# A change to a kernel

A Trainium2 kernel in raw Bass. Each change is traced through the code before it is run; then its result is given, and at the end why.

## The inputs

From the reference program:

~~~python
kernel_name = 'mk_gnn_preln_d4_gnn_r32_5a5eee'
~~~

The reference program's inputs, by name, type and shape:

~~~text
x: float32 [50000, 128]
src: int32 [50000]
dst: int32 [50000]
edge_weight: float32 [50000]
L0_gnn_W1: float32 [128, 128]
L0_gnn_b1: float32 [128]
L0_gnn_W2: float32 [128, 128]
L0_gnn_b2: float32 [128]
L1_gnn_W: float32 [128, 256]
L1_gnn_b: float32 [128]
L2_gnn_W_self1: float32 [128, 256]
L2_gnn_W_neigh1: float32 [128, 256]
L2_gnn_b1: float32 [256]
L2_gnn_W_self2: float32 [256, 128]
L2_gnn_W_neigh2: float32 [256, 128]
L2_gnn_b2: float32 [128]
L3_gnn_We1: float32 [257, 128]
L3_gnn_be1: float32 [128]
L3_gnn_We2: float32 [128, 128]
L3_gnn_be2: float32 [128]
L3_gnn_Wu1: float32 [256, 128]
L3_gnn_bu1: float32 [128]
L3_gnn_Wu2: float32 [128, 128]
L3_gnn_bu2: float32 [128]
L3_gnn_gamma: float32 [128]
L3_gnn_beta: float32 [128]
~~~

## The kernel

This version passes the check below. Parts that the changes do not touch are left out, as marked.

~~~python
from contextlib import ExitStack
import concourse.bass as bass
from concourse import mybir
F32 = mybir.dt.float32
F16 = mybir.dt.float16
BF16 = mybir.dt.bfloat16
I32 = mybir.dt.int32
ALU = mybir.AluOpType
ACT = mybir.ActivationFunctionType
ds = bass.ds
P = 128
NODES = 50000
EDGES = 50000
BLOCKS = 392
TILES = 392
NP = BLOCKS * P
# ... lines 17 to 26 left out
BC = BLOCKS // Q4
GROUPS = BLOCKS // Q4
TURNS = GROUPS // 2
# ... lines 30 to 34 left out
STRIPES = GROUPS - 1
REST = (NODES - FULL * W4) // Q4
EPS = 1e-5
LEADE = 7
assert STEPS % US == 0 and WINS == GROUPS and TILES == GC * GROUPS and FULL == GROUPS - 1 and NODES % Q4 == 0
class Chain:
# ... lines 41 to 58 left out
        return self.i, self.per, self.done - self.first * self.per + self.k - less
    def after(self, mark):
        if not isinstance(mark, int):
            mark = mark[0] * mark[1] + mark[2]
        self.eng.wait_ge(self.sem, mark)
# ... lines 64 to 89 stand in the diff
            return ctx.enter_context(nc.sbuf_tensor(name, shape, dt))
        def tmp(name, shape, dt=F32):
            return early.enter_context(nc.sbuf_tensor(name, shape, dt))
        def sem(name):
            return ctx.enter_context(nc.semaphore(name))
# ... lines 95 to 99 left out
        tabs = [dram("table_a", [NP, P]), dram("table_b", [NP, P])]
        pairs = dram("table_pairs", [2 * NP, P])
        states = {d: dram(f"state{d}", [GROUPS, P, W4]) for d in (1, 2, 3, 4, 5)}
        own_d = dram("own_products", [GROUPS, P, 2 * W4])
        h5_d = dram("h5_turned", [GROUPS, P, W4])
        e_d = dram("messages", [(TILES + US) * P, P])
# ... lines 106 to 114 left out
        def q(t):
            return t.rearrange("p (j d) -> p j d", j=Q4)
        def four(t):
            return t[:, :].rearrange("p (o d) -> p o d", o=1).broadcast_to([P, Q4, P])
# ... lines 119 to 127 left out
        tab_w = sb("tab_w", [1, GROUPS + 6], I32); tab_s = sb("tab_s", [1, GROUPS], I32); tab_t0 = sb("tab_t0", [1, WINS + 2], I32)
        six = [sb(f"six{k}", [P, 8 * GC], I32) for k in range(2)]
        dix = [sb(f"dix{k}", [P, 8 * GC], I32) for k in range(2)]
        SX = sb("SX", [P, 2, W4]); w2, b2bc = (SX[:, 0, k * P:(k + 1) * P] for k in range(2)); wlT = sb("wlT", [P, 2, P])
# ... lines 132 to 134 left out
        we1 = sb("we1", [P, 2, P])
# ... lines 136 to 140 left out
        sb2bc = sb("sb2bc", [P, P]); be1bc = sb("be1bc", [P, P]); bu2bc = sb("bu2bc", [P, P])
        XZ = sb("XZ", [P, 4, W4]); XB = XZ[:, 0:2, :]; Z = XZ[:, 2:4, :]; HO = sb("HO", [P, 2, W4]); HT = sb("HT", [P, 2, W4])
        MS = HO[:, :, :].rearrange("p b (j d) -> p (b j) d", j=Q4)
        T12 = sb("T12", [P, 2, 2, W4]); T1 = T12[:, :, 0, :]; T2 = T12[:, :, 1, :]; src2T = sb("src2T", [P, TILES], I32)
# ... lines 145 to 189 left out
        H = sb("H", [P, 2, 2, W4])
# ... lines 191 to 217 left out
        s_var = sem("variances_made"); s_sd = sem("deviations_made"); s_pre = sem("rows_prepared"); s_ho = sem("rows_normed"); s_tr = sem("rows_turned"); s_ht = sem("turned_copied")
        s_mm = sem("products_made"); s_t1 = sem("table_copied"); s_t2 = sem("state_added")
        s_mma = sem("hidden_products"); s_hid = sem("hidden_made"); s_fin = sem("output_made")
        s_row = sem("rows_scaled")
        s_es = sem("edges_summed"); s_gl = sem("messages_made")
        in_ = pair("rows_loaded"); late = pair("late_loaded")
        st = pair("table_stored"); sv = pair("state_stored"); sh = pair("turned_stored")
        est = pair("messages_stored"); etl = pair("messages_loaded")
        ONE = {"pre": [1, 1, 1, 1, 0, 1, 1], "var": [1, 0, 1, 1, 0, 1, 1], "sd": [1, 0, 1, 1, 0, 1, 1], "ho": [1, 1, 1, 1, 0, 1, 0], "tr": [1, 1, 1, 1, 0, 1, 1], "ht": [1] * 7,
               "mm": [1, 1, 1, 0, 1, 1, 1], "t1": [1, 1, 1, 0, 1, 1, 0], "t2": [0, 0, 1, 0, 1, 1, 0],
               "row": [0, 0, 1, 1, 0, 1, 0], "mma": [0, 0, 0, 0, 1, 0, 1], "hid": [0, 0, 0, 0, 1, 0, 1]}
        TURN = {"in": [16, 16, 16, 16, 32, 16, 32], "late": [0, 0, 0, 0, 16, 0, 16], "st": [16] * 7,
                "sv": [0, 16, 16, 16, 16, 16, 0], "sh": [0, 0, 0, 16, 0, 16, 0]}
        def at(d, w):
            return GROUPS * sum(ONE[w][:d])
# ... lines 233 to 237 left out
        def settled(eng, d):
            for what, sems in (("st", st), ("sv", sv), ("sh", sh)):
# ... lines 240 to 242 left out
        def entries(eng, table, n, most):
            return [nc.s_assert_within(v, 0, most, skip_runtime_bounds_check_because=why) for v in
                    nc.values_load_multi_w_load_instructions(table, engines=[eng.engine], min_val=0, max_val=most,
# ... lines 246 to 254 left out
        def Z4(i, b):
            k = i % 2
            return H[:, :, :, :].rearrange("p k b d -> p (k b d)")[:, ds(k * (2 * W4) + b * W4, W4)]
# ... lines 258 to 272 left out
        def _(sp):
# ... lines 274 to 285 left out
            def load0(i, b):
                g = 2 * i + b
                need(sp, s_ho, g - 3)
                stand(sp)
                need(sp, s_var, g - 1)
# ... lines 291 to 295 left out
            def store0(i, b):
                sp.wait_ge(s_t1, 2 * i + b + 1)
                stand(sp)
                sp.dma_start(rows(tabs[0], 2 * i + b), T1[:, b, :]).then_inc(st[b], 16)
            def spot(g, most):
                return entries(sp, tab_s[0:1, ds(g, 1)], 1, most * W4)[0]
# ... lines 302 to 305 left out
            staggered(sp, [(1, load0), (9, store0)])
# ... lines 307 to 310 left out
            def placed(d, table, buf, ready, done):
                def do(i, b):
                    g = 2 * i + b
                    sp.wait_ge(ready[0], g + (at(d, ready[1]) + 1))
                    stand(sp)
                    sp.dma_start(node_rows(table, spot(g, FULL)), buf[:, b, :]).then_inc(done[b], 16)
                return do
            def whole_rows(d, table, buf, ready, done):
                def do(i, b):
                    g = 2 * i + b
                    sp.wait_ge(ready[0], g + (at(d, ready[1]) + 1))
                    stand(sp)
                    sp.dma_start(table[g], Z4(i, b) if buf is H else buf[:, b, :]).then_inc(done[b], 16)
                return do
            def loaded(d, table, buf, free, done):
                def do(i, b):
                    g = 2 * i + b
                    need(sp, free[0], g + (at(d, free[1]) - 1))
                    stand(sp)
                    sp.dma_start(buf[:, b, :] if len(buf.shape) == 3 else buf[:, b, 0, :], table[g]).then_inc(done[b], 16)
                return do
# ... lines 332 to 334 left out
            def load1(i, b):
# ... lines 336 to 338 left out
                if isinstance(g, int) and g == FULL:
                    sp.dma_start(XB[0:REST, b, :], rest(1)).then_inc(in_[b], 16)
                    return
                sp.dma_start(XB[:, b, :], striped(a["x"], spot(g, FULL - 1))).then_inc(in_[b], 16)
            def store1(i, b):
# ... lines 344 to 352 stand in the diff
                sp.wait_ge(s_oa, g + 1)
                stand(sp)
                sp.wait_ge(s_ob, g + 1)
                stand(sp)
                sp.dma_start(own_d[g], both(b)).then_inc(sh[b], 16)
            def load_own(i, b):
                g = 2 * i + b
                need(sp, s_as, g - 1)
# ... lines 361 to 368 stand in the diff
                stand(sp)
                sp.wait_ge(s_t2, g + (at(5, "t2") + 1))
                stand(sp)
                sp.dma_start(node_rows(pairs.rearrange("(n k) d -> n (k d)", k=2), spot(g, FULL)), both(b)).then_inc(st[b], 16)
            kept(3, "sv", sv)
            kept(3, "sh", sh)
            sp.wait_ge(s_rst, 16)
            def scales4(i, b):
                g = 2 * i + b
# ... lines 378 to 388 stand in the diff
            sp.wait_ge(s_dr, 16)
            sp.wait_ge(win_done, 5 * WINS)
            sp.dma_start(tab_p[:, :, :], steps_d[:, :, :]).then_inc(s_steps, 16)
            def store_edges(i, b):
# ... lines 393 to 396 left out
            def load_edges(i, b):
# ... lines 398 to 408 left out
            def late6(i, b):
                g = 2 * i + b
                need(sp, s_fin, g - 1)
                stand(sp)
                sp.dma_start(XB[:, b, :], states[5][g]).then_inc(late[b], 16)
            def load6(i, b):
# ... lines 415 to 417 left out
                sp.dma_start(H[:, b, 0, :], h5_d[g]).then_inc(in_[b], 16)
                sp.dma_start(RB[b], deg_row.rearrange("(g j) p -> g (j p)", j=Q4)[ds(g, 1), :]).then_inc(in_[b], 16)
            def store6(i, b):
                g = 2 * i + b
                sp.wait_ge(s_fin, g + 1)
                stand(sp)
                if isinstance(g, int) and g == FULL:
# ... lines 425 to 431 stand in the diff
        def _(pool):
            nc.gpsimd.memset(src_o[:], PAD_NODE).then_inc(s_pad, 1)
            nc.gpsimd.memset(dst_o[:], PAD_NODE).then_inc(s_pad, 1)
            nc.gpsimd.memset(ew_o[:], 0.0).then_inc(s_pad, 1)
# ... lines 436 to 467 left out
            def lists(turn, h, both):
                col = turn * (16 * GC) + h * (8 * GC)
                n = 8 * GC if not isinstance(turn, int) or turn < GROUPS // 16 else (GROUPS % 16) * GC
# ... lines 471 to 474 left out
            def phase(ph, table):
                for k in range(2):
                    pool.wait_ge(st[k], turns(ph + 1, "st"))
# ... lines 478 to 504 left out
                whole = GROUPS // 16
# ... lines 506 to 534 left out
                for c in range(GROUPS % 16):
                    once(whole, c)
                arrived(GROUPS % 16, whole)
                copied[0] += 2 * whole + 1
            pool.wait_ge(s_er, Q4)
            for ph in range(6):
                phase(ph, pairs if ph == 5 else tabs[ph % 2])
        @block.scalar
        def _(act):
            def copy(dst_, src_):
                return nc.scalar.activation(dst_, src_, ACT.Copy)
            def normed(d, src_):
                def do(i, b):
                    g = 2 * i + b
                    act.wait_ge(s_pre, g + (at(d, "pre") + 1))
                    need(act, s_tr, g + (at(d, "tr") - 1))
                    if d == 3:
                        need(act, st[b], turns(3, "st", i))
                    for j in range(Q4):
                        cell = q(rows_of(i, b) if d == 0 else Z4(i, b) if d in (2, 3, 5) else src_[:, b, :])[:, j, :]
                        if d == 0:
                            last = nc.scalar.activation(q(HO[:, b, :])[:, j, :], cell, ACT.Relu, bias=bix[:, ds(g * Q4 + j, 1)], scale=scx[:, ds(g * Q4 + j, 1)])
                        elif d == 1:
                            last = nc.scalar.activation(q(HO[:, b, :])[:, j, :], cell, ACT.Relu, bias=0.0, scale=nsr[:, ds(g * Q4 + j, 1)])
                        else:
                            last = nc.scalar.activation(q(HO[:, b, :])[:, j, :], cell, ACT.Relu, bias=BI[:, b, j:j + 1], scale=SC[:, b, j:j + 1])
                    last.then_inc(s_ho, 1)
                return do
            def deviations(d, free):
                def do(i, b):
                    g = 2 * i + b
                    act.wait_ge(s_var, g + (at(d, "var") + 1))
                    need(act, free[0], g + free[1] - 1)
                    nc.scalar.activation(SD[:, b, :], MV[:, b, :, 1], ACT.Sqrt, bias=epsc[:, 0:1]).then_inc(s_sd, 1)
                return do
            def turned(d):
                def do(i, b):
                    g = 2 * i + b
                    act.wait_ge(s_tr, g + (at(d, "tr") + 1))
                    if d == 6:
                        need(act, s_mma, g + (at(d, "mma") - 1))
                    elif d != 3:
                        need(act, s_mm, g + (at(d, "mm") - 1))
                    if d == 3:
                        need(act, s_own, g - 1)
                    if d == 5:
                        need(act, sh[b], turns(d, "sh", i))
                    copy(HT[:, b, :], ps[3] if d == 0 else pt).then_inc(s_ht, 1)
                return do
            def turned_stored(d, table):
                def do(i, b):
                    g = 2 * i + b
                    act.wait_ge(s_ht, g + (at(d, "ht") + 1))
                    act.dma_start(table[g], HT[:, b, :]).then_inc(sh[b], 16)
                return do
            def product(d):
                def do(i, b):
                    g = 2 * i + b
                    act.wait_ge(s_mm, g + (at(d, "mm") + 1))
                    need(act, st[b], turns(d, "st", i))
                    from_ = [q(ps[6 + b] if d == 0 else ps[5 + b])] if d < 2 else half_of(d, b, 0)
                    for part, bank in zip(parts_of(d, b, 0), from_):
                        last = copy(part, bank)
                    last.then_inc(s_t1, 1)
                return do
            def sums(ph):
                def do(i, b):
                    w = 2 * i + b
                    spot = entries(act, tab_a[0:1, ds(w, 1), :].rearrange("o w k -> o (w k)"), 4, AGR * W4)
                    spot[0:2] = [nc.s_assert_within(x, 0, 3 * W4, skip_runtime_bounds_check_because=why) for x in spot[0:2]]
                    act.wait_ge(win_done, w + (WINS * ph + 1))
                    used = {2: "var", 3: "var", 4: "ht", 5: "var"}.get(ph + 1, "pre")
                    need(act, {"var": s_var, "ht": s_ht, "pre": s_pre}[used], w + (at(ph + 1, used) - 2))
                    need(act, ev_act, w + WINS * ph)
                    copy(AG[:, ds(spot[2], W4)], banks[:, ds(spot[0], W4)]).then_inc(ev_first, 1)
                    copy(AG[:, ds(spot[3], W4)], banks[:, ds(spot[1], W4)]).then_inc(ev_act, 1)
                return do
# ... lines 612 to 619 left out
            loads = [
                (w1[:, :], a["L0_gnn_W1"]), (w2[:, :], a["L0_gnn_W2"]), (wl[:, :], a["L1_gnn_W"]),
# ... lines 622 to 624 left out
                (we1[:, :, :], a["L3_gnn_We1"][0:2 * P].rearrange("(h p) n -> p h n", h=2)),
# ... lines 626 to 629 left out
                (sb2bc[:, :], bc(a["L2_gnn_b2"])), (be1bc[:, :], bc(a["L3_gnn_be1"])), (bu2bc[:, :], bc(a["L3_gnn_bu2"])),
# ... lines 631 to 641 left out
            staggered(act, [(0, signs)])
            act.wait_ge(s_clamp, 1)
            for t in (nsrc, nsr, ndr):
                last = nc.scalar.activation(t[:, :], t[:, :], ACT.Sqrt)
            last.then_inc(s_pow, 1)
            staggered(act, [(3, deviations(0, (s_pre, at(0, "pre")))), (9, product(0)), (7, turned(0)), (5, normed(0, None))])
# ... lines 648 to 663 stand in the diff
                nc.scalar.activation(H[:, b, 0, :], H[:, b, 0, :], ACT.Relu, bias=b1col[:, 0:1])
                nc.scalar.activation(H[:, b, 1, :], H[:, b, 1, :], ACT.Relu, bias=b1col[:, 1:2]).then_inc(s_hid, 1)
            def step_tiles(i, b):
                w = 2 * i + b
                v = nc.values_load_multi_w_load_instructions(
                    tab_p[0:1, ds(w, 1), :].rearrange("o w k -> o (w k)"), engines=[act.engine], min_val=0, max_val=1 << 28,
                    skip_runtime_bounds_check_because=why)[1]
                rows_at = [nc.s_assert_within(x, 0, (RING - 1) * P, skip_runtime_bounds_check_because=why) for x in v[0:8]]
                act.wait_ge(tiles_ready, ((v[15] >> 16) & 511) + (TILES * 3 + 1))
                act.wait_ge(win_done, w + WINS * 3)
                for k in range(US):
# ... lines 675 to 683 stand in the diff
                nc.scalar.activation(ES[:, b, :], ES[:, b, :], ACT.Gelu).then_inc(s_gl, 1)
            def hidden6(i, b):
                g = 2 * i + b
                act.wait_ge(s_mma, g + (at(6, "mma") + 1))
                need(act, s_mm, g + (at(6, "mm") - 1))
                nc.scalar.activation(H[:, b, 1, :], ps[5], ACT.Gelu, bias=bu1col[:, 0:1]).then_inc(s_hid, 1)
            def copied6(i, b):
                g = 2 * i + b
                full_ = min(g + 2, WINS) if isinstance(g, int) else g + 2
                act.wait_ge(ev_act, full_ + WINS * 5)
# ... lines 694 to 700 stand in the diff
            pe.wait_ge(s_cv, 4)
            pe.wait_ge(s_w, 16 * (NLOADS - 1))
            for h in range(2):
                nc.tensor.transpose(ps[6][:, h * P:(h + 1) * P], wl[:, h * P:(h + 1) * P], ident[:, :])
# ... lines 705 to 721 left out
            staggered(pe, [(0, counted)])
# ... lines 723 to 733 left out
            for t, (k, src_) in enumerate(((6, deg), (7, dego))):
# ... lines 735 to 767 left out
            def turn_rows(d, src_):
                def do(i, b):
                    g = 2 * i + b
                    if d == 6:
                        pe.wait_ge(s_pre, g + (at(d, "pre") + 1))
                    else:
                        pe.wait_ge(s_ho, g + (at(d, "ho") + 1))
                    need(pe, s_ht, g + at(d, "ht"))
                    for j in range(Q4):
                        last = nc.tensor.transpose(q(ps[3] if d == 0 else pt)[:, j, :], q(src_[:, b, :])[:, j, :], ident[:, :])
                    last.then_inc(s_tr, 1)
                return do
            def products(d, w):
                def do(i, b):
                    g = 2 * i + b
                    pe.wait_ge(s_ht, g + (at(d, "ht") + 1))
                    need(pe, s_t1, g + at(d, "t1") - (1 if d < 2 else 0))
                    if d in (2, 5):
                        need(pe, s_t2, g + at(d, "t2"))
                    for j in range(Q4):
                        lhs = q(HT[:, b, :])[:, j, :]
                        if d < 2:
                            last = mm(q(ps[6 + b] if d == 0 else ps[5 + b])[:, j, :], lhs, w, start=True, stop=True)
                        else:
                            half = ps[5 + j // 2][:, (j % 2) * 2 * P:(j % 2 + 1) * 2 * P]
                            last = mm(half, lhs, w, start=True, stop=(d != 2), skip_group_check=(d == 2))
                            if d == 2:
                                last = mm(half[:, P:2 * P], ones3[:, :], lb3[:, :], start=False, stop=True, skip_group_check=True)
                    last.then_inc(s_mm, 1)
                return do
            staggered(pe, [(0, ranked), (8, products(0, w1[:, :])), (6, turn_rows(0, HO))])
            for n in range(3 * Q4):
                kind, c = divmod(n, Q4)
                pe.wait_ge(s_ge, n + 1)
                mm(ps[kind][:, 0:TABW[kind]], ones_h[0:BC, :], ge[:, c, 0:TABW[kind]], start=(c == 0), stop=(c == Q4 - 1)).then_inc(s_tabm, 1)
            pe.wait_ge(s_rr, GROUPS * CH + 2)
# ... lines 804 to 808 left out
            pe.wait_ge(s_t1, GROUPS)
            for c in range(Q4):
                pe.wait_ge(s_sel, 2 * c + 1)
                for h, (lo, hi) in enumerate(((0, 512), (512, STEPS))):
# ... lines 813 to 815 left out
                for h, (lo, hi) in enumerate(((0, 512), (512, STEPS))):
# ... lines 817 to 819 left out
            def walk(ph):
                if ph == 5:
                    pe.wait_ge(s_steps, 16)
                need(pe, ev_act, WINS * ph)
                need(pe, s_t1, at(ph + 1, "t1"))
                need(pe, s_t2, at(ph + 1, "t2"))
                for k in range(2):
                    mm(ps[k][:, 0:1], zero_h[:, 0:P], zero_h[:, 0:1], start=True, stop=False, skip_group_check=True)
                def do(i, b):
                    w = 2 * i + b
                    v = nc.values_load_multi_w_load_instructions(
                        tab_p[0:1, ds(w, 1), :].rearrange("o w k -> o (w k)"), engines=[pe.engine], min_val=0, max_val=1 << 28,
                        skip_runtime_bounds_check_because=why)[1]
                    rows_at = [nc.s_assert_within(x, 0, (RING - 1) * P if ph < 5 else (US - 1) * P, skip_runtime_bounds_check_because=why) for x in v[0:8]] if ph != 3 else None
                    sums_at = [nc.s_assert_within(x, 0, 15 * P, skip_runtime_bounds_check_because=why) for x in list(v[8:13]) + [x & 2047 for x in v[13:16]]]
                    fresh_at = [nc.s_assert_within(x >> 16, 0, 3 * W4, skip_runtime_bounds_check_because=why) for x in (v[14], v[13])]
                    need(pe, ev_act, w + (WINS * ph - 1))
                    mm(banks[:, ds(fresh_at[0], 1)], zero_h[:, 0:P], zero_h[:, 0:1], start=True, stop=False, skip_group_check=True)
                    pe.wait_ge(oh_ready, w + (WINS * ph + 1))
                    if ph == 3:
                        pe.wait_ge(s_ms, w + 1)
                    elif ph < 5:
                        pe.wait_ge(tiles_ready, ((v[15] >> 16) & 511) + (TILES * ph + 1))
                        source = M[:, :, :].rearrange("p t d -> p (t d)")
                    else:
                        pe.wait_ge(etl[b], i * 16 + 16)
                        source = M[:, (2 + b) * US:(3 + b) * US, :].rearrange("p t d -> p (t d)")
                    for k in range(US):
                        if k == US // 2:
                            need(pe, ev_first, w + WINS * ph)
                            mm(banks[:, ds(fresh_at[1], 1)], zero_h[:, 0:P], zero_h[:, 0:1], start=True, stop=False, skip_group_check=True)
                        if ph == 3:
                            last = mm(banks[:, ds(sums_at[k], P)], MS[:, k, :], OH[:, b * US + k, :],
                                      start=False, stop=False, skip_group_check=True)
                            continue
                        last = mm(banks[:, ds(sums_at[k], P)], OH[:, b * US + k, :], source[:, ds(rows_at[k], P)],
# ... lines 856 to 863 stand in the diff
                need(pe, s_oa, g)
                need(pe, s_ob, g)
# ... lines 866 to 872 stand in the diff
                need(pe, s_as, g)
                for h in range(2):
                    last = mm(ps[5 + h], wn1[:, h * P:(h + 1) * P], HT[:, b, :], start=True, stop=True)
                last.then_inc(s_mma, 1)
            def out4(i, b):
                g = 2 * i + b
                pe.wait_ge(s_hid, g + (at(4, "hid") + 1))
                need(pe, s_t1, g + at(4, "t1"))
                need(pe, s_t2, g + at(4, "t2"))
                for j in range(Q4):
                    half = ps[7 - 3 * (j // 2)][:, (j % 2) * 2 * P:(j % 2 + 1) * 2 * P]
# ... lines 884 to 891 stand in the diff
                pe.wait_ge(in_[b], turns(6, "in", i) + 32)
                need(pe, s_hid, g + at(6, "hid"))
                need(pe, s_var, g + (at(6, "var") - 1))
                for j in range(Q4):
                    mm(q(ps[6 + b])[:, j, :], q(H[:, b, 0, :])[:, j, :], ident[:, :], start=(j == 0), stop=False, skip_group_check=True)
                mm(ps[5], wu1[:, 0, :], H[:, b, 0, :], start=True, stop=False)
                mm(ps[5], wm[:, :], HT[:, b, :], start=False, stop=False)
                mm(ps[5], cm[:, :], RB[b], start=False, stop=True).then_inc(s_mma, 1)
            def out6(i, b):
                g = 2 * i + b
                pe.wait_ge(s_hid, g + (at(6, "hid") + 1))
# ... lines 903 to 909 stand in the diff
            chain = Chain(dve, link_v)
            link = chain.link
            v.memset(oh_bk[:], 0.0)
            v.memset(dhi[:, TILES:TILES + 1], 0.0)
# ... lines 914 to 951 left out
            for f, t in enumerate((src_o[:, :], dst_o[:, :], ew_o[:, :].bitcast(I32))):
# ... lines 953 to 959 left out
            v.tensor_copy(wlT[:, 0, :], ps[6][:, P:2 * P])
            v.tensor_copy(wlT[:, 1, :], ps[6][:, 0:P])
# ... lines 962 to 992 left out
            staggered(dve, [(0, hist)])
# ... lines 994 to 1065 left out
            def rank(k):
                def do(i, b):
                    g = 2 * i + b
                    c = b * CH + k
                    rank_onehot(g * CH + (k + 1), c + 1)
                    dve.wait_ge(s_rank, g * CH + (k + 1))
                    v.tensor_tensor_reduce(junk[:, c % 2, :], ps[4 + c % 2][:, 0:BLOCKS], oh_bk[:, c, :], 1.0, 0.0,
                                           ALU.mult, ALU.add, posf[:, c:c + 1]).then_inc(s_rr, 1)
                return do
            marks0 = {}
            def stats0(i, b):
# ... lines 1077 to 1079 left out
                marks0["stats"] = chain.mark(last)
            def variances0(i, b):
                chain.after(marks0["stats"])
# ... lines 1083 to 1085 left out
                last.then_inc(s_var, 1)
            def roots0(i, b):
                g = 2 * i + b
                dve.wait_ge(s_sd, g + 1)
                marks0["roots"] = chain.mark(v.reciprocal(scx[:, ds(g * Q4, Q4)], SD[:, b, :]))
            def scales0(i, b):
                g = 2 * i + b
                chain.after(marks0["roots"])
                marks0["scales"] = chain.mark(v.tensor_tensor(scx[:, ds(g * Q4, Q4)], scx[:, ds(g * Q4, Q4)], nsrc[:, ds(g * Q4, Q4)], ALU.mult))
            def offsets0(i, b):
                g = 2 * i + b
                chain.after(marks0["scales"])
                v.scalar_tensor_tensor(bix[:, ds(g * Q4, Q4)], MV[:, b, :, 0], -1.0, scx[:, ds(g * Q4, Q4)], ALU.mult, ALU.mult).then_inc(s_pre, 1)
# ... lines 1099 to 1104 left out
            staggered(dve, [(0, rank(0)), (4, roots0), (0, rank(1)), (4, scales0), (0, rank(2)), (4, offsets0), (2, stats0),
                            (0, rank(3)), (2, variances0), (0, placed_rows)], chain, 3)
            for n in range(3 * Q4):
                kind, c = divmod(n, Q4)
# ... lines 1109 to 1119 left out
            def sorted_fields(k):
                for c in range(Q4):
                    n = k * Q4 + c
                    part = slice(c * BC, (c + 1) * BC)
# ... lines 1124 to 1131 left out
                    if k == 0:
                        v.tensor_scalar(src2T[:, part], got, 2.0, None, ALU.mult)
                    v.tensor_copy((srcT, dstT, ewT)[k][:, part], got).then_inc(s_er, 1)
# ... lines 1135 to 1144 left out
            link(v.tensor_scalar(tab_w[:, 0:GROUPS], ls_i[:, :].rearrange("o (c t) -> o c t", t=GC)[:, :, GC - 1], 3, None, ALU.logical_shift_right))
# ... lines 1146 to 1191 left out
            def biased1(i, b):
                dve.wait_ge(in_[b], turns(1, "in", i) + 16)
                need(dve, sv[b], turns(1, "sv", i))
                v.tensor_tensor(q(T2[:, b, :]), q(XB[:, b, :]), four(b2bc), ALU.add).then_inc(s_x1, 1)
            def constants():
                for row, what in ((lanes_p, lane), (b1_p, b1bc)):
                    last = v.tensor_copy(row, what[:, :])
                link(last)
            def onehots(ph):
                def do(i, b):
                    w = 2 * i + b
                    need(dve, win_done, w + (WINS * ph - 1))
                    lanes = (lanes_p if ph in (0, 1, 2, 4) else lane[:, :]).rearrange("p (o d) -> p o d", o=1).broadcast_to([P, US, P])
                    ids = dstrel[:, ds(w * US, US)].rearrange("p (s o) -> p s o", o=1).broadcast_to([P, US, P])
                    v.tensor_tensor(OH[:, b * US:(b + 1) * US, :], lanes, ids, ALU.is_equal).then_inc(oh_ready, 1)
                return do
# ... lines 1208 to 1217 left out
            def pre1(i, b):
                g = 2 * i + b
                summed(0, g)
                need(dve, s_ho, g + (at(1, "ho") - 1))
                scaled(i, b, ndr, lambda j: b1_p, Z[:, b, :]).then_inc(s_pre, 1)
            settled(dve, 0)
            constants()
            node, part = (T2[:, k, 0:TILES].bitcast(I32) for k in range(2))
            v.tensor_scalar(node, dstT[:, :], P - 1, 2, ALU.bitwise_and, ALU.logical_shift_left)
            link(v.tensor_scalar(part, dstT[:, :], 7, Q4 - 1, ALU.logical_shift_right, ALU.bitwise_and))
            link(v.tensor_tensor(node, node, part, ALU.bitwise_or))
# ... lines 1229 to 1235 stand in the diff
                    g = 2 * i + b
                    dve.wait_ge(s_sd, g + (at(d, "sd") + 1))
                    need(dve, s_ho, g + (at(d, "ho") - 1))
                    marks["roots"] = chain.mark(v.reciprocal(SC[:, b, :], SD[:, b, :]))
                def offsets(i, b):
                    chain.after(marks["roots"])
                    v.scalar_tensor_tensor(BI[:, b, :], MV[:, b, :, 0], -1.0, SC[:, b, :], ALU.mult, ALU.mult).then_inc(s_pre, 1)
                def summed_rows(i, b):
# ... lines 1244 to 1246 left out
                    need(dve, s_ho, g + (at(d, "ho") - 3))
                    if d in (3, 5):
                        need(dve, sv[b], turns(d, "sv", i) - TURN["sv"][d])
                    scaled(i, b, col, lambda j: q(XB[:, b, :])[:, j, :], Z4(i, b)).then_inc(s_row, 1)
                def stats(i, b):
                    dve.wait_ge(s_row, 2 * i + b + (at(d, "row") + 1))
                    stand(dve)
                    for j in range(Q4):
                        last = v.bn_stats(ST[:, b, j, :], q(Z4(i, b))[:, j, :])
                    marks["stats"] = chain.mark(last)
                def variances(i, b):
                    chain.after(marks["stats"])
# ... lines 1259 to 1261 left out
                    last.then_inc(s_var, 1)
                return roots, offsets, summed_rows, stats, variances
            def added(d, other, done, what):
                def do(i, b):
                    g = 2 * i + b
                    dve.wait_ge(s_t1, g + (at(d, "t1") + 1))
                    need(dve, done[b], turns(d, what, i))
                    for part, bank, more in zip(parts_of(d, b, 1), half_of(d, b, 1), other(i, b)):
                        last = v.tensor_tensor(part, bank, more, ALU.add)
                    last.then_inc(s_t2, 1)
# ... lines 1272 to 1279 stand in the diff
                dve.wait_ge(s_own, g + 1)
                need(dve, sh[b], turns(3, "sh", i))
                v.tensor_copy(T12[:, b, 1, :], ps[6]).then_inc(s_ob, 1)
            def hidden_sums(i, b):
                g = 2 * i + b
                dve.wait_ge(in_[b], turns(4, "in", i) + 32)
                dve.wait_ge(s_mma, g + (at(4, "mma") + 1))
                need(dve, s_mm, g + (at(4, "mm") - 1))
# ... lines 1288 to 1294 stand in the diff
                summed(3, g)
                dve.wait_ge(rl[b], i * 16 + 16)
                need(dve, s_mma, g + (at(4, "mma") - 1))
                v.tensor_tensor(HT[:, b, :], held(i, b), ES[:, b, :], ALU.mult).then_inc(s_ht, 1)
# ... lines 1299 to 1310 stand in the diff
                dve.wait_ge(tiles_ready, c * GC + (TILES * 5 + GC))
                need(dve, est[b], i * 16)
                for j in range(GC):
                    last = v.scalar_tensor_tensor(q(ES[:, b, :])[:, j, :], we1c[:, :], ewT[:, ds(c * GC + j, 1)],
# ... lines 1315 to 1317 left out
            def updated(i, b):
                g = 2 * i + b
                dve.wait_ge(s_mm, g + (at(6, "mm") + 1))
                link(v.tensor_tensor(q(Z[:, b, :]), q(ps[6 + b]), four(bu2bc), ALU.add))
                spread(6, b, Z[:, b, :]).then_inc(s_var, 1)
            def final(i, b):
# ... lines 1324 to 1326 left out
                dve.wait_ge(late[b], turns(6, "late", i) + 16)
                for j in range(Q4):
                    v.tensor_tensor(q(XB[:, b, :])[:, j, :], q(XB[:, b, :])[:, j, :], bet[:, :], ALU.add)
                need(dve, st[b], turns(6, "st", i))
                for j in range(Q4):
                    last = v.scalar_tensor_tensor(q(T2[:, b, :])[:, j, :], q(Z[:, b, :])[:, j, :], MV[:, b, j, 0:1], gam[:, :], ALU.subtract, ALU.mult)
                link(last)
                for j in range(Q4):
# ... lines 1335 to 1341 stand in the diff
        "L3_gnn_Wu2", "L3_gnn_bu2", "L3_gnn_gamma", "L3_gnn_beta"]
def kernel(**inputs):
    import numpy as _np
    import concourse.bacc as _bacc
# ... lines 1346 to 1356 left out
~~~

## The check

Each version is built for the chip and then run in the instruction-level simulator with its race detector on. The run must end, and the outputs must be finite and agree with the reference within bounds. A version can fail by a data race, a semaphore race, a deadlock, NaN or inf, wrong values, a read of memory that it has not written, or a refusal by the build. The simulator fills memory that was never written with NaN and refuses most reads of bytes that still belong to an earlier tile.

## Change 1, to the kernel above

~~~diff
--- before.py
+++ after.py
@@ -64,26 +64,26 @@
     def link(self, ins):
         self.after(self.mark(ins))
 def staggered(eng, parts, chain=None, links=0):
-    most = max(lag for lag, _ in parts)
+    parts = [part if len(part) == 3 else (*part, part[0]) for part in parts]
+    ends = sorted((g + depth, k, g) for k, (lag, _, depth) in enumerate(parts) for g in range(GROUPS - lag, GROUPS))
+    most = max(lag for lag, _, _ in parts)
     first = max(1, (most + 3) // 2)
     first += (TURNS - first) % 2
     for n in range(2 * first):
-        for lag, do in parts:
+        for lag, do, _ in parts:
             if n >= lag:
                 do(*divmod(n - lag, 2))
     with eng.Fori(first, TURNS - 1, 2) as i:
         if chain:
             chain.turn(i, 2 * links, first)
         for b in range(4):
-            for lag, do in parts:
+            for lag, do, _ in parts:
                 back, parity = divmod(b - lag, 2)
                 do(i + back, parity)
         if chain:
             chain.over(TURNS)
-    for n in range(GROUPS, GROUPS + most):
-        for lag, do in parts:
-            if n - lag < GROUPS:
-                do(*divmod(n - lag, 2))
+    for _, k, g in ends:
+        parts[k][1](*divmod(g, 2))
 def program(nc, a, out):
     with ExitStack() as ctx, ExitStack() as early:
         def sb(name, shape, dt=F32):
@@ -344,9 +344,9 @@
                 sp.wait_ge(s_x1, 2 * i + b + 1)
                 stand(sp)
                 sp.dma_start(states[1][2 * i + b], T2[:, b, :]).then_inc(sv[b], 16)
-            staggered(sp, [(1, load1), (3, store1), (5, placed(1, tabs[1], T1, (s_t1, "t1"), st))])
+            staggered(sp, [(1, load1, 0), (3, store1, 0.5), (5, placed(1, tabs[1], T1, (s_t1, "t1"), st), 2.5)])
             kept(1, "sv", sv)
-            staggered(sp, [(1, loaded(2, states[1], XB, (s_row, "row"), in_)), (5, placed(2, tabs[0], T1, (s_t1, "t1"), st)), (5, whole_rows(2, states[2], T2, (s_t2, "t2"), sv))])
+            staggered(sp, [(1, loaded(2, states[1], XB, (s_row, "row"), in_), -1.2), (5, placed(2, tabs[0], T1, (s_t1, "t1"), st), 2.7), (5, whole_rows(2, states[2], T2, (s_t2, "t2"), sv), 2.8)])
             kept(2, "sv", sv)
             def store_own(i, b):
                 g = 2 * i + b
@@ -361,8 +361,8 @@
                 stand(sp)
                 sp.dma_start(Z[:, b, :], own_d[g][:, 0:W4]).then_inc(in_[b], 16)
                 sp.dma_start(SX[:, b, :], own_d[g][:, W4:2 * W4]).then_inc(in_[b], 16)
-            staggered(sp, [(3, placed(3, tabs[1], HO, (s_ho, "ho"), st)), (0, loaded(3, states[2], XB, (s_row, "row"), in_)),
-                           (2, whole_rows(3, states[3], H, (s_var, "var"), sv)), (6, store_own)])
+            staggered(sp, [(3, placed(3, tabs[1], HO, (s_ho, "ho"), st), 1.8), (0, loaded(3, states[2], XB, (s_row, "row"), in_)),
+                           (2, whole_rows(3, states[3], H, (s_var, "var"), sv), 0.9), (6, store_own, 5)])
             def placed5(i, b):
                 g = 2 * i + b
                 sp.wait_ge(s_t1, g + (at(5, "t1") + 1))
@@ -378,11 +378,11 @@
                 need(sp, s_ht, g + (at(4, "ht") - 1))
                 stand(sp)
                 sp.dma_start(ES[:, b, :], rdr_row.rearrange("(g j) p -> g (j p)", j=Q4)[ds(g, 1), :].broadcast_to([P, W4])).then_inc(rl[b], 16)
-            staggered(sp, [(0, scales4), (1, load_own), (3, loaded(4, states[3], XB, (s_t2, "t2"), late)),
-                           (5, placed(4, tabs[0], T1, (s_t1, "t1"), st)), (5, whole_rows(4, states[4], T2, (s_t2, "t2"), sv))])
+            staggered(sp, [(0, scales4), (1, load_own, 0), (3, loaded(4, states[3], XB, (s_t2, "t2"), late), 0.4),
+                           (5, placed(4, tabs[0], T1, (s_t1, "t1"), st), 2.3), (5, whole_rows(4, states[4], T2, (s_t2, "t2"), sv), 2.35)])
             kept(4, "sv", sv)
-            staggered(sp, [(0, loaded(5, states[4], XB, (s_row, "row"), in_)), (1, whole_rows(5, states[5], H, (s_var, "var"), sv)),
-                           (3, placed5)])
+            staggered(sp, [(0, loaded(5, states[4], XB, (s_row, "row"), in_)), (1, whole_rows(5, states[5], H, (s_var, "var"), sv), 0.9),
+                           (3, placed5, 2.7)])
             kept(5, "sv", sv)
             kept(5, "sh", sh)
             sp.wait_ge(s_ezero, 16)
@@ -425,7 +425,7 @@
                     sp.dma_start(rest(6), T2[0:REST, b, :]).then_inc(st[b], 16)
                     return
                 sp.dma_start(striped(out, spot(g, FULL - 1)), T2[:, b, :]).then_inc(st[b], 16)
-            staggered(sp, [(LEADE + 3, load6), (0, store_edges), (5, load_edges), (LEADE + 5, late6), (LEADE + 7, store6)])
+            staggered(sp, [(LEADE + 3, load6, -1), (0, store_edges), (5, load_edges, -1.8), (LEADE + 5, late6, 0.1), (LEADE + 7, store6, 2.6)])
             for k in range(2):
                 sp.wait_ge(st[k], turns(7, "st"))
         @block.gpsimd
@@ -648,16 +648,16 @@
             act.wait_ge(s_rel, 1)
             act.wait_ge(s_tq, 17)
             settled(act, 0)
-            staggered(act, [(0, sums(0)), (2, turned(1)), (1, normed(1, Z)), (3, product(1))])
+            staggered(act, [(0, sums(0)), (2, turned(1), 1.7), (1, normed(1, Z), 1.0), (3, product(1), 2.3)])
             settled(act, 1)
-            staggered(act, [(4, normed(2, None)), (1, sums(1)), (3, deviations(2, (s_pre, at(2, "pre")))), (4, turned(2)), (5, product(2))])
+            staggered(act, [(4, normed(2, None), 1.2), (1, sums(1), -0.8), (3, deviations(2, (s_pre, at(2, "pre"))), 1.0), (4, turned(2), 1.9), (5, product(2), 2.5)])
             def own_first(i, b):
                 g = 2 * i + b
                 act.wait_ge(s_own, g + 1)
                 need(act, sh[b], turns(3, "sh", i))
                 copy(T12[:, b, 0, :], ps[5]).then_inc(s_oa, 1)
             settled(act, 2)
-            staggered(act, [(7, own_first), (1, sums(2)), (3, deviations(3, (s_pre, at(3, "pre")))), (5, turned(3)), (3, normed(3, None))])
+            staggered(act, [(1, sums(2), -0.8), (5, turned(3), 2.4), (3, deviations(3, (s_pre, at(3, "pre"))), 1.0), (7, own_first, 4.6), (3, normed(3, None), 1.2)])
             def hidden4(i, b):
                 g = 2 * i + b
                 act.wait_ge(s_as, g + 1)
@@ -675,9 +675,9 @@
                     last = copy(MS[:, k, :], M[:, :, :].rearrange("p t d -> p (t d)")[:, ds(rows_at[k], P)])
                 last.then_inc(s_ms, 1)
             settled(act, 3)
-            staggered(act, [(6, product(4)), (0, step_tiles), (1, sums(3)), (4, hidden4)])
+            staggered(act, [(6, product(4), 2.2), (0, step_tiles), (1, sums(3), -0.8), (4, hidden4, 1.2)])
             settled(act, 4)
-            staggered(act, [(4, normed(5, None)), (1, sums(4)), (3, deviations(5, (s_pre, at(5, "pre")))), (4, turned(5)), (5, product(5)), (4, turned_stored(5, h5_d))])
+            staggered(act, [(4, normed(5, None), 1.2), (1, sums(4), -0.8), (3, deviations(5, (s_pre, at(5, "pre"))), 1.0), (4, turned(5), 1.9), (5, product(5), 2.5), (4, turned_stored(5, h5_d), 2.6)])
             def messages(i, b):
                 c = 2 * i + b
                 act.wait_ge(s_es, c + 1)
@@ -694,7 +694,7 @@
                 need(act, s_tr, g + (at(6, "tr") - 1))
                 copy(T1[:, b, :], held(i, b)).then_inc(s_pre, 1)
             settled(act, 5)
-            staggered(act, [(1, messages), (LEADE + 5, hidden6), (LEADE + 2, copied6), (LEADE, sums(5)), (LEADE + 6, deviations(6, (s_fin, 0))), (LEADE + 3, turned(6))])
+            staggered(act, [(1, messages, -9), (LEADE + 5, hidden6, 1.2), (LEADE + 2, copied6, 0.4), (LEADE, sums(5), -0.8), (LEADE + 6, deviations(6, (s_fin, 0)), 1.9), (LEADE + 3, turned(6), 0.6)])
         @block.tensor
         def _(pe):
             mm = nc.tensor.matmul
@@ -856,8 +856,8 @@
                                   start=False, stop=False, skip_group_check=True)
                     last.then_inc(win_done, 1)
                 return do
-            staggered(pe, [(0, walk(0)), (3, products(1, w2[:, :])), (2, turn_rows(1, HO))])
-            staggered(pe, [(0, walk(1)), (4, products(2, wlT[:, :, :].rearrange("p k d -> p (k d)"))), (3, turn_rows(2, HO))])
+            staggered(pe, [(0, walk(0)), (3, products(1, w2[:, :]), 2.0), (2, turn_rows(1, HO), 1.5)])
+            staggered(pe, [(0, walk(1)), (4, products(2, wlT[:, :, :].rearrange("p k d -> p (k d)")), 2.1), (3, turn_rows(2, HO), 1.7)])
             def own3(i, b):
                 g = 2 * i + b
                 pe.wait_ge(s_ht, g + (at(3, "ht") + 1))
@@ -866,7 +866,7 @@
                 for h in range(2):
                     last = mm(ps[5 + h], ws1[:, h * P:(h + 1) * P], HT[:, b, :], start=True, stop=True)
                 last.then_inc(s_own, 1)
-            staggered(pe, [(0, walk(2)), (4, turn_rows(3, HO)), (6, own3)])
+            staggered(pe, [(0, walk(2)), (4, turn_rows(3, HO), 1.9), (6, own3, 3.2)])
             def hidden4(i, b):
                 g = 2 * i + b
                 pe.wait_ge(s_ht, g + (at(4, "ht") + 1))
@@ -884,8 +884,8 @@
                     for h in range(2):
                         last = mm(half, q(H[:, b, h, :])[:, j, :], w42[:, h, :, :].rearrange("p k d -> p (k d)"), start=(h == 0), stop=(h == 1))
                 last.then_inc(s_mm, 1)
-            staggered(pe, [(0, walk(3)), (3, hidden4), (4, out4)])
-            staggered(pe, [(0, walk(4)), (4, products(5, we1[:, :, :].rearrange("p k d -> p (k d)"))), (3, turn_rows(5, HO))])
+            staggered(pe, [(0, walk(3)), (3, hidden4, 0.5), (4, out4, 1.5)])
+            staggered(pe, [(0, walk(4)), (4, products(5, we1[:, :, :].rearrange("p k d -> p (k d)")), 2.1), (3, turn_rows(5, HO), 1.7)])
             def hidden6(i, b):
                 g = 2 * i + b
                 pe.wait_ge(s_ht, g + (at(6, "ht") + 1))
@@ -903,7 +903,7 @@
                 for j in range(Q4):
                     last = mm(q(ps[6 + b])[:, j, :], q(H[:, b, 1, :])[:, j, :], wu2[:, :], start=False, stop=True, skip_group_check=True)
                 last.then_inc(s_mm, 1)
-            staggered(pe, [(0, walk(5)), (3, turn_rows(6, T1)), (4, hidden6), (5, out6)])
+            staggered(pe, [(0, walk(5)), (3, turn_rows(6, T1), 0.5), (4, hidden6, 0.7), (5, out6, 1.3)])
         @block.vector
         def _(dve):
             v = nc.vector
@@ -1229,7 +1229,7 @@
             link(v.tensor_scalar(part, dstT[:, :], 9, 9, ALU.logical_shift_right, ALU.logical_shift_left))
             link(v.tensor_tensor(node, node, part, ALU.bitwise_or))
             link(v.tensor_scalar(dstT[:, :], node, 2.0, 1.0, ALU.mult, ALU.add))
-            staggered(dve, [(0, onehots(0)), (2, pre1), (2, biased1)])
+            staggered(dve, [(0, onehots(0)), (2, pre1, 0.5), (2, biased1, 0.2)])
             def walked(d, col):
                 marks = {}
                 def roots(i, b):
@@ -1272,8 +1272,8 @@
                 return do
             settled(dve, 1)
             roots, offsets, summed_rows, stats, variances = walked(2, ndr)
-            staggered(dve, [(4, summed_rows), (4, stats), (4, variances), (0, onehots(1)), (4, roots), (4, offsets),
-                            (6, added(2, lambda i, b: [q(Z4(i, b))], sv, "sv"))], chain, 2)
+            staggered(dve, [(4, summed_rows, 0.3), (4, stats, 0.4), (4, variances, 0.5), (0, onehots(1)), (4, roots, 1.1), (4, offsets, 1.15),
+                            (6, added(2, lambda i, b: [q(Z4(i, b))], sv, "sv"), 2.55)], chain, 2)
             settled(dve, 2)
             def own_second(i, b):
                 g = 2 * i + b
@@ -1288,7 +1288,7 @@
                 v.tensor_tensor(H[:, b, 0, :], ps[5], Z[:, b, :], ALU.add)
                 v.tensor_tensor(H[:, b, 1, :], ps[6], SX[:, b, :], ALU.add).then_inc(s_as, 1)
             roots, offsets, summed_rows, stats, variances = walked(3, rdr)
-            staggered(dve, [(8, own_second), (4, summed_rows), (4, stats), (4, variances), (0, onehots(2)), (4, roots), (4, offsets)], chain, 2)
+            staggered(dve, [(4, summed_rows, 0.3), (4, stats, 0.4), (4, variances, 0.5), (0, onehots(2)), (4, roots, 1.1), (4, offsets, 1.15), (7, own_second, 4.6)], chain, 2)
             settled(dve, 3)
             def pre4(i, b):
                 g = 2 * i + b
@@ -1299,12 +1299,12 @@
             def based4(i, b):
                 dve.wait_ge(late[b], turns(4, "late", i) + 16)
                 link(v.tensor_tensor(q(XB[:, b, :]), q(XB[:, b, :]), four(sb2bc), ALU.add))
-            staggered(dve, [(0, onehots(3)), (6, added(4, lambda i, b: [q(XB[:, b, :])[:, 2 * h:2 * h + 2, :] for h in range(2)], sv, "sv")), (4, hidden_sums), (2, pre4), (5, based4)], chain, 1)
+            staggered(dve, [(0, onehots(3)), (6, added(4, lambda i, b: [q(XB[:, b, :])[:, 2 * h:2 * h + 2, :] for h in range(2)], sv, "sv"), 2.2), (4, hidden_sums, 0.9), (2, pre4, 0.3), (5, based4, 1.9)], chain, 1)
             settled(dve, 4)
             constants()
             roots, offsets, summed_rows, stats, variances = walked(5, rdr)
-            staggered(dve, [(4, summed_rows), (4, stats), (4, variances), (0, onehots(4)), (4, roots), (4, offsets),
-                            (6, added(5, lambda i, b: [four(be1bc)], st, "st"))], chain, 2)
+            staggered(dve, [(4, summed_rows, 0.3), (4, stats, 0.4), (4, variances, 0.5), (0, onehots(4)), (4, roots, 1.1), (4, offsets, 1.15),
+                            (6, added(5, lambda i, b: [four(be1bc)], st, "st"), 2.55)], chain, 2)
             settled(dve, 5)
             def edges6(i, b):
                 c = 2 * i + b
@@ -1335,7 +1335,7 @@
                     last = v.scalar_tensor_tensor(q(T2[:, b, :])[:, j, :], q(T2[:, b, :])[:, j, :], SC[:, b, j:j + 1], q(XB[:, b, :])[:, j, :], ALU.mult, ALU.add)
                 last.then_inc(s_fin, 1)
             L = LEADE
-            staggered(dve, [(0, edges6), (L + 6, updated), (L - 1, onehots(5)), (L + 7, final)], chain, 4)
+            staggered(dve, [(0, edges6), (L + 6, updated, 1.5), (L - 1, onehots(5), -2), (L + 7, final, 2.0)], chain, 4)
 _INS = ["x", "src", "dst", "edge_weight", "L0_gnn_W1", "L0_gnn_b1", "L0_gnn_W2", "L0_gnn_b2", "L1_gnn_W",
         "L1_gnn_b", "L2_gnn_W_self1", "L2_gnn_W_neigh1", "L2_gnn_b1", "L2_gnn_W_self2", "L2_gnn_W_neigh2",
         "L2_gnn_b2", "L3_gnn_We1", "L3_gnn_be1", "L3_gnn_We2", "L3_gnn_be2", "L3_gnn_Wu1", "L3_gnn_bu1",
~~~

### Trace

1. The hunks, in order.
- `staggered`: each part gets a third field, a depth. The prologue and the `Fori` body still use lags. The epilogue is now sorted by `(g + depth, k, g)` over the same set, g in `range(GROUPS - lag, GROUPS)`.
- SP lists of layers 1 to 6: depths only.
- ACT lists: depths. In layer 3, `own_first` moves behind `sums`, `turned` and `deviations`. It touches ps[5] and T12[:, b, 0].
- PE lists: depths only.
- DVE lists: depths. In layer 3, `own_second` goes from (8, first) to (7, last). It touches ps[6] and T12[:, b, 1].
- Last layer: depths on load6, load_edges, late6, store6, messages, hidden6, copied6, sums, deviations, turned, updated, onehots and final, and on PE's turn_rows, hidden6 and out6.

2. Sizes. GROUPS = 392/4 = 98 and TURNS = 49. For most = 8, `first` = 5; for most = 7, it is also 5. For most = 14 it is 8, made 9 by parity. The last loop trip has i = 47, so its ticks are n = 94..97. The sorted list holds exactly the old (part, g) pairs, ascending in g within a part. A two-field part gets depth = lag and so keeps the old order n = g + lag. Nothing is lost or repeated.

3. Is `own_second` moved in the steady loop? First at tick g+8 and last at tick g+7 are the same place in DVE's order. `own_first(n-7)` now follows `deviations(n-3)`, which waits for variances(n-3) at DVE tick n+1. Before that DVE runs own_second(n-7). It needs own3(n-7) from PE tick n-1 and store_own(n-9) from SP tick n-3. Neither needs own_first(n-7). PE's own3(n-6) waits for own_first(n-7) through `need(pe, s_oa, g)`, and that wait also protects ps[5]. No cycle.

4. Layer 1 epilogue, using g + depth as a time: load 0, biased .2, pre .5, normed 1.0, turn 1.5, turned 1.7, products 2.0, product 2.3, placed 2.5. The reuse waits point backwards: pre(g) needs normed(g-2) at g-1, turn(g) needs turned(g-1) at g+.7, and product(g) needs placed(g-2) at g+.5. Consistent.

5. Layer 2: sums(97) at 96.2 comes before summed_rows(96) at 96.3. Then variances .5, deviations 1.0, roots 1.1, normed 1.2, turn 1.7, turned 1.9, products 2.1, product 2.5, added 2.55, stores 2.7 and 2.8. products(g) needs product(g-1) at 1.5 and added(g-1) at 1.55. loaded(97) at 95.8 needs row 95, made at 95.3. `marks["stats"]` is used at .5 before the next stats at 1.4. These orders agree.

6. Layer 3: own3(g) at 3.2 waits for own_first(g-1), listed at g+3.6. Is that a cycle? ACT's entry just before it, turned(g+1) at g+3.4, needs turn(g+1) at g+2.9, which PE issues before own3(g), and own3(g-1). Putting own3 at 3.7 leaves PE's order unchanged (the next turn is at g+3.9) and satisfies every edge. It only stalls.

7. Layer 4: pre4 .3, PE hidden4 .5, hidden_sums .9, ACT hidden4 1.2, out4 1.5, based4 1.9, product and added 2.2 on different engines, stores 2.3 and 2.35. late loaded(g) at .4 needs added(g-2) at g+.2. Layer 5: turned(g) at 1.9 needs turned_stored(g-2) at g+.6, already issued on ACT. added(g) needs placed5(g-2) at g+.7. Both layers drain.

8. Last layer, the start of each epilogue.
- ACT: deviations has lag 13 and depth 1.9, so deviations(85) = 86.9 and deviations(86) = 87.9. hidden6(86) = 87.2. messages has lag 1 and depth -9, so messages(97) = 88.0. The order is dev 85, hidden 86, dev 86, messages 97.
- DVE: final has lag 14 and depth 2.0: final(84) = 86.0, final(85) = 87.0. updated has lag 13 and depth 1.5: updated(85) = 86.5, updated(86) = 87.5. The order is final 84, updated 85, final 85, updated 86.
- SP is still in its steady tick n = 97, in list order: load6(87), store_edges(97), load_edges(92), late6(85), store6(83).

9. Can messages(97) be reached? deviations(86) waits `act.wait_ge(s_var, g + (at(d, "var") + 1))`. at(6, "var") is 4·98 = 392, so it needs 479, which only updated(86) supplies. On DVE, updated(86) stands behind final(85), which has `dve.wait_ge(late[b], turns(6, "late", i) + 16)` with i = 42, b = 1. That count comes from late6(85). On SP the lag is LEADE + 5 = 12, so late6(85) is at n = 97, behind store_edges(97).

10. What does store_edges(97) wait for? Its body is left out. The printed lines leave one sensible reading: messages applies Gelu in place on `ES[:, b, :]` and increments s_gl; edges6 reuses ES under `need(dve, est[b], i * 16)`, one store per chunk. So the store of chunk 97 is the consumer of s_gl at 98. messages(97) supplies it.

11. The circle is therefore messages(97) → deviations(86) → updated(86) → final(85) → late6(85) → store_edges(97) → messages(97). Does anything earlier break it? final(84) uses late6(84) from SP tick 96, and store_edges(96) there uses messages(96) from ACT tick 97, so the engines do arrive at this state. deviations(85) needs updated(85), whose out6(85) is fed by steady work, so it passes as well. The Trainium skill's PSUM page calls the VectorE and ScalarE queues strict FIFO, so neither updated(86) nor messages(97) can overtake. The old epilogue ran messages(97) first at n = 98, before deviations(85), so the circle was absent.

12. Remaining: PE's order in the last layer follows its own lags, and onehots(92) at 90 comes after the blocked point. A race in this tail would come later than the stall.

13. Weighing: layers 1 to 5 drain in a consistent order. In the last layer, ACT, DVE and SP each hold the instruction the next one needs, on every schedule. The only unprinted link is store_edges waiting for its message. The forecast is a hang as the last layer's loops end.

Verdict before the run: it deadlocks (chance of passing: 9 in 100).

### Result

The version deadlocked.

~~~text
DeadlockException: Deadlock detected!
simulate(): machine quiescent with 17 timeline(s) still parked — deadlock:
  core 0 I-14768: parked on SemWait { wait: SyncWait { sync_type: semaphore, id: 175, ant_name: Some("variances_made"), wait_mode: sem_ge_imm, wait_value: Some(479), wait_reg: None }, receive_overhead_ns: 4 }
  core 0 I-2831: parked on SemWait { wait: SyncWait { sync_type: semaphore, id: 189, ant_name: Some("messages_made"), wait_mode: sem_ge_reg, wait_value: None, wait_reg: Some("SP_tmp_2828") }, receive_overhead_ns: 0 }
  core 0 I-32035: parked on SemWait { wait: SyncWait { sync_type: semaphore, id: 193, ant_name: Some("late_loaded1"), wait_mode: sem_ge_imm, wait_value: Some(1472), wait_reg: None }, receive_overhead_ns: 7 }
[cut]
~~~

## Trying a fix

Step 11's circle: `variances_made` 479 is deviations(86), `late_loaded1` 1472 = 784 + 672 + 16 is final(85), and the `messages_made` wait is likely store_edges(97). Step 12 missed that walk(92), ahead of PE's hidden6(88), needs sums(91), which ACT lists after its hidden6(88). All four last-layer lists need lag order.

~~~diff
--- before.py
+++ after.py
@@ -426,5 +426,5 @@
                     return
                 sp.dma_start(striped(out, spot(g, FULL - 1)), T2[:, b, :]).then_inc(st[b], 16)
-            staggered(sp, [(LEADE + 3, load6, -1), (0, store_edges), (5, load_edges, -1.8), (LEADE + 5, late6, 0.1), (LEADE + 7, store6, 2.6)])
+            staggered(sp, [(LEADE + 3, load6), (0, store_edges), (5, load_edges), (LEADE + 5, late6), (LEADE + 7, store6)])
             for k in range(2):
                 sp.wait_ge(st[k], turns(7, "st"))
@@ -695,5 +695,5 @@
                 copy(T1[:, b, :], held(i, b)).then_inc(s_pre, 1)
             settled(act, 5)
-            staggered(act, [(1, messages, -9), (LEADE + 5, hidden6, 1.2), (LEADE + 2, copied6, 0.4), (LEADE, sums(5), -0.8), (LEADE + 6, deviations(6, (s_fin, 0)), 1.9), (LEADE + 3, turned(6), 0.6)])
+            staggered(act, [(1, messages), (LEADE + 5, hidden6), (LEADE + 2, copied6), (LEADE, sums(5)), (LEADE + 6, deviations(6, (s_fin, 0))), (LEADE + 3, turned(6))])
         @block.tensor
         def _(pe):
@@ -904,5 +904,5 @@
                     last = mm(q(ps[6 + b])[:, j, :], q(H[:, b, 1, :])[:, j, :], wu2[:, :], start=False, stop=True, skip_group_check=True)
                 last.then_inc(s_mm, 1)
-            staggered(pe, [(0, walk(5)), (3, turn_rows(6, T1), 0.5), (4, hidden6, 0.7), (5, out6, 1.3)])
+            staggered(pe, [(0, walk(5)), (3, turn_rows(6, T1)), (4, hidden6), (5, out6)])
         @block.vector
         def _(dve):
@@ -1336,5 +1336,5 @@
                 last.then_inc(s_fin, 1)
             L = LEADE
-            staggered(dve, [(0, edges6), (L + 6, updated, 1.5), (L - 1, onehots(5), -2), (L + 7, final, 2.0)], chain, 4)
+            staggered(dve, [(0, edges6), (L + 6, updated), (L - 1, onehots(5)), (L + 7, final)], chain, 4)
 _INS = ["x", "src", "dst", "edge_weight", "L0_gnn_W1", "L0_gnn_b1", "L0_gnn_W2", "L0_gnn_b2", "L1_gnn_W",
         "L1_gnn_b", "L2_gnn_W_self1", "L2_gnn_W_neigh1", "L2_gnn_b1", "L2_gnn_W_self2", "L2_gnn_W_neigh2",
~~~

Two-field parts take depth = lag, so the last layer drains in the order that passed before: messages(97) first, sums(91) and onehots(92) ahead of what waits behind walk(92), load_edges(93) ahead of store6(88). PE's list must match, since out6(94) before turn_rows(95) would block ACT's turned(95). Layers 1 to 5 keep their depths, and the run had reached the last layer. A fault reported only at the end, such as wrong values from an earlier drain, remains a small risk. Chance of passing: 90 in 100.

The patched version passed the check.

The run shows that the program ends when the last layer drains in lag order; nothing was run on a chip. The patch cures the fault but takes back the change's new drain order in the last layer, while layers 1 to 5 keep theirs. "All four last-layer lists need lag order" claims too much: by the printed waits, PE could keep its depths if ACT, DVE and SP had consistent ones. No hunk ran alone. The reading of `store_edges` guessed at left-out lines, hence "likely".

## Why change 1 failed

Each engine issues its own list in order, so every engine's drain must fit one common order of the waits, including the ticks that other engines still run in their steady loops. On SP, late6(85) stands behind store_edges(97) in tick 97. The new depths put messages(97) behind deviations(86) on ACT and updated(86) behind final(85) on DVE, which closes the circle of step 11. On PE, walk(g) stands before hidden6(g-4) and out6(g-5), and the new ACT and DVE orders broke that too. Before the change one tick count ordered every drain by lag and kept this. The Trainium skill's PSUM page calls ScalarE and VectorE queues strict FIFO, so a chip would hang too (not run).

The trace in hindsight. The forecast was right. Steps 8 to 11 decided it, with 479, i = 42 and b = 1 recounted correctly. One clause is false, and the verdict does not rest on it: step 12 says that PE's order in the last layer follows its own lags, but PE's list carries depths, so out6(93) at 94.3 comes before turn_rows(95) at 95.5, the reverse of the lag order. Step 10 rested on left-out lines; the SP timeline parked on `messages_made` bears its reading out. Step 12 was too quick: it did not follow PE's steady walk(92), although onehots(92) at 90 stands behind updated(87) at 88.5, which needs out6(87), behind walk(92). In the patched version onehots(92) is at 98, before updated(87) at 100. Nothing in the results speaks against the drains of layers 1 to 5 in steps 4 to 7: they keep their depths in the patched version, which passed.

To carry over. When a pipeline's drain is reordered on engines with different lags, list each engine's order where the drains begin and follow every wait to its supplier, including engines still in their steady loop.
